# A change to a kernel

A Trainium2 kernel in raw Bass. Each change is traced through the code before it is run; then its result is given, and at the end why.

## The inputs

From the reference program:

~~~python
kernel_name = 'mk_xattn_seq_d1_seqx_r2_6139e0'
~~~

The reference program's inputs, by name, type and shape:

~~~text
x: float32 [4, 1024, 512]
ctx_1024: float32 [4, 1024, 512]
L0_xattn_qkv_w: float32 [1536, 512]
L0_xattn_sa_out_w: float32 [512, 512]
L0_xattn_sa_out_b: float32 [512]
L0_xattn_r_w1: float32 [128, 512]
L0_xattn_r_b1: float32 [128]
L0_xattn_r_w2: float32 [1, 128]
L0_xattn_r_b2: float32 [1]
L0_xattn_ca_in_w: float32 [1536, 512]
L0_xattn_ca_in_b: float32 [1536]
L0_xattn_ca_out_w: float32 [512, 512]
L0_xattn_ca_out_b: float32 [512]
L0_xattn_ff_w1: float32 [2048, 512]
L0_xattn_ff_b1: float32 [2048]
L0_xattn_ff_w2: float32 [512, 2048]
L0_xattn_ff_b2: float32 [512]
L0_xattn_n1_g: float32 [512]
L0_xattn_n1_b: float32 [512]
L0_xattn_n2_g: float32 [512]
L0_xattn_n2_b: float32 [512]
L0_xattn_n3_g: float32 [512]
L0_xattn_n3_b: float32 [512]
~~~

## The kernel

This version passes the check below. Parts that the changes do not touch are left out, as marked.

~~~python
import math
from collections import namedtuple
from contextlib import ExitStack
import concourse.bass as bass
from concourse import mybir
ALU = mybir.AluOpType
ACT = mybir.ActivationFunctionType
AX = mybir.AxisListType
F32 = mybir.dt.float32
F32R = mybir.dt.float32r
BF16 = mybir.dt.bfloat16
P = 128
B, S, D = 4, 1024, 512
# ... lines 14 to 21 left out
HALVES = S // TOK
# ... lines 23 to 31 left out
KB = 1024
SET_AT = (0, 36 * KB, 72 * KB)
PROBS_AT = 108 * KB
# ... lines 35 to 638 left out
            dve.tensor_tensor(x, self.ring[:, self.mix_seq(i, u) % self.RING, :], x, ALU.add).then_inc(self.joined, 1)
            dve.wait_ge(self.joined, n + 1)
            dve.bn_stats(self.stats[:, u, :], x).then_inc(self.measured, 1)
        def aggregate(i):
            dve.wait_ge(self.measured, (i + 1) * SUB)
            for u in range(SUB):
                last = dve.bn_aggr(self.mv[:, u, :], self.stats[:, u, :])
            last.then_inc(self.aggregated, 1)
            dve.wait_ge(self.aggregated, i + 1)
            dve.tensor_scalar_add(self.var[:], self.mv[:, :, 1], EPS).then_inc(self.var_ready, 1)
        def norm(i):
            dve.wait_ge(self.rstd_ready, i + 1)
            if i >= 1:
                dve.wait_ge(self.turned, i * KC)
            for u in range(SUB):
                last = dve.tensor_scalar(self.xn[:, u, :], self.x[:, i % 2, u, :], self.mv[:, u, 0:1],
                                         self.rstd[:, u:u + 1], ALU.subtract, ALU.mult)
            last.then_inc(self.normed, 1)
        def turn(i, c):
            dve.wait_ge(self.turned_out, 2 * (i * KC + c + 1))
            dve.tensor_tensor(self.x_lo[:, c, :], self.xt[:, c, :], self.x_hi[:, c, :].bitcast(F32),
                              ALU.subtract).then_inc(self.x_lo_done, 1)
        dve.tensor_scalar(self.scaled_bias[:], self.q_bias[:], self.chans[0][1], None, ALU.mult).then_inc(self.bias_scaled, 1)
        for u in range(KC):
            dve.wait_ge(self.w_hi_done, u + 1)
            dve.tensor_tensor(self.pieces[u][2], self.pieces[u][3], self.pieces[u][1].bitcast(F32),
                              ALU.subtract).then_inc(self.ow_lo_done, 1)
        self.order(mix, aggregate, norm, turn, lambda i, k: None, beside)
    def tensor(self, pe, beside):
        def bank_free(seq):
            was = seq - self.RING
            mixes = [self.mix_seq(i, u) for i in range(TILES) for u in range(SUB)]
            if was in mixes:
                pe.wait_ge(self.joined, mixes.index(was) + 1)
            elif was >= 0:
                pe.wait_ge(self.hi_ready, was - sum(m < was for m in mixes) + 1)
        def mix(i, u):
            seq, cols = self.mix_seq(i, u), slice(u * P, (u + 1) * P)
            bank_free(seq)
            for c in range(KC):
                if i == 0 and u == 0:
                    pe.wait_ge(self.ow_lo_done, c + 1)
                if u == 0:
                    pe.wait_ge(self.o_lo_done, i * KC + c + 1)
                last = three(pe, self.ring[:, seq % self.RING, :],
                             [(self.o_hi[:, i % 2, c, cols], self.o_lo[:, i % 2, c, cols], self.w_hi[:, 0, c, :],
                               self.w_lo[:, 0, c, :])], c == 0, c == KC - 1)
            last.then_inc(self.filled, 1)
        def turn(i, c):
            n = i * KC + c
            if c == 0:
                pe.wait_ge(self.normed, i + 1)
            if n >= 2:
                pe.wait_ge(self.turned_out, 2 * (n - 1))
            for u in range(SUB):
                last = pe.transpose(self.tr[:, c % 2, u * P:(u + 1) * P], self.xn[:, u, c * P:(c + 1) * P], self.ident[:])
            last.then_inc(self.turned, 1)
        def chan(i, k):
            seq, cols = self.chan_seq(i, k), slice(k * P, (k + 1) * P)
            bank_free(seq)
            if i == 0 and k == 0:
                pe.wait_ge(self.w_lo_done, KC)
            for c in range(KC):
                if k == 0:
                    pe.wait_ge(self.x_lo_done, i * KC + c + 1)
                last = three(pe, self.ring[:, seq % self.RING, :],
                             [(self.w_hi[:, 1, c, cols], self.w_lo[:, 1, c, cols], self.x_hi[:, c, :], self.x_lo[:, c, :])],
                             c == 0, c == KC - 1)
            last.then_inc(self.filled, 1)
        self.order(mix, lambda i: None, lambda i: None, turn, chan, beside)
Programs = namedtuple("Programs", "sync scalar gpsimd vector tensor early_units stored set_left half_left left")
def attention(place, tag, sem, ident, q_hi, q_lo, k_hi, k_lo, v, out, vacated, keep=None, mask_qk=None,
              narrow=False):
    causal = keep is not None
    MAX_ROW = AUG + 1 if causal else AUG
    ROWS = MAX_ROW + 2
    steps = [(h, t, max(0, t * P - h * TOK) if causal else 0) for h in range(HALVES)
             for t in range((h + 1) * TOK // P if causal else KT)]
    last_step = {h: max(n for n, st in enumerate(steps) if st[0] == h) for h in range(HALVES)}
    NS, NBLOCKS = len(steps), len(steps) * HG
# ... lines 719 to 732 stand in the diff
        return k in rests and not (n == N - 1 and k in direct)
    NF, NR = 5, 5
    def home(n, k):
        if k in firsts:
            return (n * len(firsts) + firsts.index(k)) % NF
        return NF + (n * len(rests) + rests.index(k)) % NR
    BANKS = 3
    turns = [("scores", b) for b in range(HG)]
    for n in range(N):
        for k in range(NS):
            for j in range(HG):
                if n * NBLOCKS + (k + 1) * HG + j < N * NBLOCKS:
                    turns.append(("scores", n * NBLOCKS + (k + 1) * HG + j))
                if j == VISIT_HEAD:
                    turns += [("sums", (n - sum_at[h] // NS) * HALVES + h) for h in range(HALVES)
                              if sum_at[h] % NS == k and n >= sum_at[h] // NS]
    turns.append(("sums", N * HALVES - 1))
    turn_of = {what: r for r, what in enumerate(turns)}
    bank_at = lambda what, number: turn_of[what, number] % BANKS
    START = TURN * HG + TURN_HEAD
    busy = [0.0] * NS
    busy[TURN] += 0.6
    for h in range(HALVES):
        busy[(last_step[h] + LATE + 1) % NS] += 0.7
        busy[(sum_at[h] + 1) % NS] += 1.7
    free = []
    for at in range(NBLOCKS):
        k, j = divmod((START + at) % NBLOCKS, HG)
        step_us = 0.3 + 3.1 * (TOK - steps[k][2]) / TOK
        free.append(max(0.1, step_us - busy[k]) / 2 if j in (0, 1) else 0)
    slot_of, acc = [], 0.0
    unit_size = [0.15 + 0.133 * ((u % KT) + 1 if causal else KT) for u in range(UNITS)]
    for u in range(UNITS):
        x, at = acc / sum(unit_size) * sum(free), 0
        while x >= free[at]:
            x -= free[at]
            at += 1
        slot_of.append(START + at - NBLOCKS)
        acc += unit_size[u]
    if not causal:
        slots = []
        for k in range(NS):
            beside = [j for h in range(HALVES) for j in ((0, 1, 2) if sum_at[h] % NS == k else
                                                         (0,) if (sum_at[h] + 1) % NS == k else ())]
            slots += [k * HG + j for j in beside or (0, 1)]
        slot_of = sorted(at if at < START else at - NBLOCKS for at in slots)
        assert len(slot_of) == UNITS
    if causal:
        bank_of = [(0, 1, 2, 3, 0, 2, 0, 2)[u % KT] for u in range(UNITS)]
        reach = [(2, 3, 3, 4, 3, 2, 2, 2)[u % KT] for u in range(UNITS)]
    else:
        bank_of, reach = [u % 2 * 2 for u in range(UNITS)], [2] * UNITS
    def unit_bank(n, u):
        return 0 if narrow and n == 0 else bank_of[u]
    def unit_before(n, u):
        if narrow and n == 0:
            return u
        if narrow and n == 1 and u < 2:
            return UNITS
        return n * UNITS + u + 1 - reach[u]
    next_units = [[[u for u in range(UNITS) if slot_of[u] == k * HG + j] for j in range(HG)] for k in range(NS)]
    later_units = [[[u for u in range(UNITS) if slot_of[u] + NBLOCKS == k * HG + j] for j in range(HG)]
                   for k in range(NS)]
    early_units = [u for u in range(UNITS) if slot_of[u] < 0]
    qs = [place(f"{tag}qs{p}", SET_AT[p], [P, HG, S], F32R) for p in range(SETS)]
    ks = [place(f"{tag}ks{p}", SET_AT[p] + 16 * KB, [P, HG, S], F32R) for p in range(SETS)]
    vs = [place(f"{tag}vs{p}", SET_AT[p] + 32 * KB, [P, KT, P]) for p in range(SETS)]
    probs = place(tag + "probs", PROBS_AT, [P, NF + NR, HG, TOK])
    outs = place(tag + "outs", 188 * KB, [P, HALVES, TOK])
    turned_sums = place(tag + "turned_sums", 192 * KB, [P, TOK])
    neg_max = place(tag + "neg_max", SMALL_AT + 256, [P, UNITS])
    max_hi = place(tag + "max_hi", SMALL_AT + 384, [UNITS, P], F32R)
    max_lo = place(tag + "max_lo", SMALL_AT + 896, [UNITS, P], F32R)
    ones = place(tag + "ones", SMALL_AT + 1408, [P, DH])
    inverse = place(tag + "inverse", SMALL_AT + 1536, [P, TOK // 32])
    nat_ps = place.banks(tag + "nat0", 6, 2), place.banks(tag + "nat1", 0, 2)
    st_ps, pv_ps = place.banks(tag + "st", 2, BANKS), place.banks(tag + "pv", 5, 1)[:, 0, :]
    def nat(first, count):
        return nat_ps[first // 2][:, first % 2:first % 2 + count, :]
    rows_set, rows_made, ones_set = sem("rows_set"), sem("rows_made"), sem("ones_set")
# ... lines 813 to 821 left out
    def sync(sp):
# ... lines 823 to 847 left out
        def main(beside=lambda n, k: None):
            if causal:
# ... lines 850 to 864 left out
    def scalar(act):
# ... lines 866 to 877 left out
        def lead(what, arg=None):
            if what == "fill" and causal:
# ... lines 880 to 894 left out
    def gpsimd(pool):
# ... lines 896 to 923 left out
        def main(beside=lambda n, k: None):
            for n in range(N):
                for k in range(NS):
                    for h in range(HALVES):
                        back, at = divmod(sum_at[h] + 3, NS)
# ... lines 929 to 932 left out
                    if n * NS + k >= LATE and added_by_pool(*divmod(n * NS + k - LATE, NS)):
                        add(*divmod(n * NS + k - LATE, NS))
                    beside(n, k)
            for k in range(NS - LATE, NS):
# ... lines 937 to 941 left out
    def vector(dve):
        def copy_outs(n, h):
            dve.wait_ge(weighed, n * NS + last_step[h] + 1)
# ... lines 945 to 949 left out
        def maximum(n, u):
            keys = ((u % KT) + 1) * P if causal else S
# ... lines 952 to 956 left out
            if causal:
# ... lines 958 to 980 left out
        def lead(what, arg=None):
            if what == "fill":
                dve.wait_ge(rows_set, arg + 1)
                if causal:
# ... lines 985 to 992 left out
        def main(beside=lambda n, k: None):
            for n in range(N):
                for k in range(NS):
                    for h in range(HALVES):
                        back, at = divmod(last_step[h] + LATE + 1, NS)
                        if at == k and n >= back:
                            copy_outs(n - back, h)
                        back, at = divmod(sum_at[h] + 1, NS)
# ... lines 1001 to 1015 left out
    def tensor(pe):
# ... lines 1017 to 1024 left out
        def max_scores(n, u):
            p = n % SETS
            j, t = divmod(u, KT)
            keys = (t + 1) * P if causal else S
            banks = 2 if keys > 512 else 1
            width = keys // banks
            rows = AUG + 1 if causal else AUG
            if u == 0:
                kept = KEPT if causal and p == 2 else 0
                pe.wait_ge(loaded[p], ((n // SETS + 1) * LOADS + kept) * 16)
                if not causal and n < SETS:
# ... lines 1036 to 1060 left out
        def weigh(n, k):
# ... lines 1062 to 1067 left out
            for j in range(HG):
                last = pe.matmul(pv_ps[j * DH:(j + 1) * DH, first:TOK], vs[n % SETS][:, t, j * DH:(j + 1) * DH],
                                 probs[:, home(n, k), j, first:TOK],
                                 start=(t == 0), stop=(k == last_step[h]), skip_group_check=True)
            last.then_inc(weighed, 1)
        def sum_up(n, h):
            rests_of = sum(steps[k][0] <= h and added_by_pool(n, k) for k in rests)
            pe.wait_ge(added, n * len(rests) + rests_of)
            bank_free("sums", n * HALVES + h)
            bank = bank_at("sums", n * HALVES + h)
            tiles = firsts_of[h] + [k for k in rests if steps[k][0] == h and not added_by_pool(n, k)]
            for k in tiles:
                first = steps[k][2] if k in rests else 0
                for j in range(HG):
                    last = pe.matmul(st_ps[j * DH:(j + 1) * DH, bank, first:TOK], ones[:],
                                     probs[:, home(n, k), j, first:TOK], start=(k == tiles[0]),
                                     stop=(k == tiles[-1]), skip_group_check=True)
            last.then_inc(summed, 1)
        def lead(what, arg=None):
            if what == "maxima":
                if causal and arg == 0:
                    pe.wait_ge(rows_made, 2 * KEPT)
                max_scores(0, arg)
            elif what == "turn":
                turn_max(0)
            elif what == "early":
                max_scores(1, arg)
            elif what == "start":
                pe.wait_ge(ones_set, 1)
                for j in range(HG):
                    scores(0, 0, j)
        def main(beside=lambda n, k: None):
            for n in range(N):
                for k in range(NS):
                    for j in range(HG):
                        if k + 1 < NS:
                            scores(n, k + 1, j)
                        elif n < N - 1:
                            scores(n + 1, 0, j)
                        if k == TURN and j == PE_TURN_HEAD and n < N - 1:
                            turn_max(n + 1)
                        if n < N - 1:
                            for u in next_units[k][j]:
                                max_scores(n + 1, u)
                        if n < N - 2:
                            for u in later_units[k][j]:
                                max_scores(n + 2, u)
                        if j == VISIT_HEAD:
                            if n * NS + k >= LATE:
                                weigh(*divmod(n * NS + k - LATE, NS))
                            for h in range(HALVES):
                                back, at = divmod(sum_at[h], NS)
                                if at == k and n >= back:
                                    sum_up(n - back, h)
                    beside(n, k)
            for k in range(NS - LATE, NS):
                weigh(N - 1, k)
            sum_up(N - 1, HALVES - 1)
        return lead, main
    def stored(eng, count):
        for h in range(HALVES):
            eng.wait_ge(out_stored[h], 16 * count)
    def set_left(eng, n):
        eng.wait_ge(weighed, (n + 1) * NS)
    def half_left(eng):
        eng.wait_ge(summed, N * HALVES - 1)
    def left(eng):
        eng.wait_ge(weighed, N * NS)
        eng.wait_ge(summed, N * HALVES)
        eng.wait_ge(outs_copied, N * HALVES)
        eng.wait_ge(sums_turned, N * HALVES)
    return Programs(sync, scalar, gpsimd, vector, tensor, early_units, stored, set_left, half_left, left)
def tail(place, sem, ident, o_src, ow, o_b, x_src, ln_g, ln_b, w1, b1, w2, b2, out, o_ready, before):
    NC = FF // P
    LAG, BANKS, HIDS = 2, 4, 2
    AHEAD = 2
    ow_hi, ow_lo = place("m_ow_hi", 36 * KB, [P, KC, D], F32R), place("m_ow_lo", 44 * KB, [P, KC, D], F32R)
    ow_raw = place("m_ow_raw", 44 * KB, [P, KC, D])
    o_hi, o_lo = place("m_o_hi", 52 * KB, [P, KC, TOK], F32R), place("m_o_lo", 60 * KB, [P, KC, TOK], F32R)
    o = place("m_o", 60 * KB, [P, KC, TOK])
    xn = place("m_xn", 52 * KB, [P, SUB, D])
    o_bias, b2_sb = place("m_o_bias", 68 * KB, [P, D]), place("m_b2", 70 * KB, [P, D])
    x = place("m_x", 72 * KB, [P, 2, SUB, D])
    xt_hi, xt_lo = place("m_xt_hi", 88 * KB, [P, KC, TOK], F32R), place("m_xt_lo", 96 * KB, [P, KC, TOK], F32R)
    xt = place("m_xt", 96 * KB, [P, KC, TOK])
    hid_hi, hid_lo = place("m_hid_hi", 104 * KB, [P, HIDS, TOK], F32R), place("m_hid_lo", KEEP_AT, [P, HIDS, TOK], F32R)
    hid = place("m_hid", KEEP_AT, [P, HIDS, TOK])
    chunk_at = [PROBS_AT + h * 8 * KB for h in (1, 2, 0, 3, 4, 5, 6, 7, 8, 9)] + [k * 8 * KB for k in range(4)] + [188 * KB]
    w1_at = chunk_at + [32 * KB]
    w2_at = [at + 4 * KB for at in chunk_at] + [196 * KB]
    w1_hi = [place(f"m_w1_hi{c}", w1_at[c], [P, KC, P], F32R) for c in range(NC)]
    w1_lo = [place(f"m_w1_lo{c}", w1_at[c] + 2 * KB, [P, KC, P], F32R) for c in range(NC)]
    w1_raw = [place(f"m_w1_raw{c}", w1_at[c] + 2 * KB, [P, KC, P]) for c in range(NC)]
    w2_hi = [place(f"m_w2_hi{c}", w2_at[c], [P, D], F32R) for c in range(NC)]
    w2_lo = [place(f"m_w2_lo{c}", w2_at[c] + 2 * KB, [P, D], F32R) for c in range(NC)]
    w2_raw = [place(f"m_w2_raw{c}", w2_at[c] + 2 * KB, [P, D]) for c in range(NC)]
    gb, stats, mv = place("m_gb", SMALL_AT, [P, 2, KC]), place("m_stats", SMALL_AT + 32, [P, SUB, 6]), place("m_mv", SMALL_AT + 128, [P, SUB, 2])
    var, rstd, power = (place("m_var", SMALL_AT + 160, [P, SUB]), place("m_rstd", SMALL_AT + 192, [P, SUB]),
                        place("m_power", SMALL_AT + 224, [P, SUB]))
    b1_sb = place("m_b1", SMALL_AT + 1664, [P, NC])
    rings, o_ps = (place.banks("m_ring0", 6, 2), place.banks("m_ring1", 0, 2)), place.banks("m_o_ps", 2, SUB)
    ow_loaded, ow_hi_done, ow_lo_done = [sem(f"ow_loaded{c}") for c in range(KC)], sem("ow_hi_done"), sem("ow_lo_done")
    w_loaded = [sem(f"w_loaded{k}") for k in range(8)]
    w_hi_done, first_lo_done, w_lo_done = sem("w_hi_done"), sem("first_lo_done"), sem("w_lo_done")
    small_loaded = sem("small_loaded")
    o_loaded, o_hi_done, o_lo_done = sem("o_loaded"), sem("o_hi_done"), sem("o_lo_done")
    x_loaded, biased, mixed, joined = [sem(f"x_loaded{k}") for k in range(2)], sem("biased"), sem("mixed"), sem("joined")
    power_set, measured, aggregated, var_ready, rstd_ready = (sem("power_set"), sem("measured"), sem("aggregated"),
                                                             sem("var_ready"), sem("rstd_ready"))
    normed, turned, turned_out, xt_hi_done, xt_lo_done = (sem("normed"), sem("turned"), sem("turned_out"),
                                                          sem("xt_hi_done"), sem("xt_lo_done"))
    rebiased, h_filled, relu_done = sem("rebiased"), sem("h_filled"), sem("relu_done")
    hid_hi_done, hid_lo_done, multiplied = sem("hid_hi_done"), sem("hid_lo_done"), sem("multiplied")
    summed, stored = sem("summed"), sem("stored")
    pieces = []
    for c in range(NC):
        pieces.append((w1.rearrange("(k p) f -> p k f", p=P)[:, :, c * P:(c + 1) * P], w1_hi[c][:], w1_lo[c][:], w1_raw[c][:]))
        pieces.append((w2[c * P:(c + 1) * P, :], w2_hi[c][:], w2_lo[c][:], w2_raw[c][:]))
    SPLIT_AT, BIAS_AT, MIX_AT, JOIN_AT, NORM_AT, REBIAS_AT = 0, 4, 5, 6, 11, 13
    turns = [("mix", u) for u in range(SUB)] + [("turn", k) for k in range(KC)]
    for i in range(TILES):
        for c in range(NC):
            turns.append(("hidden", i * NC + c))
            if i < TILES - 1 and 0 <= c - MIX_AT < SUB:
                turns.append(("mix", (i + 1) * SUB + c - MIX_AT))
        if i < TILES - 1:
            turns += [("turn", (i + 1) * KC + k) for k in range(KC)]
    turn_of = {what: r for r, what in enumerate(turns)}
    bank_at = lambda what, number: rings[turn_of[what, number] % BANKS // 2][:, turn_of[what, number] % 2, :]
    def sync(sp):
        def load_o(i):
            if i >= 1:
                sp.wait_ge(mixed, i * SUB)
            o_ready(sp, i)
            sp.dma_start(o[:], o_src[i // HALVES, i % HALVES]).then_inc(o_loaded, 16)
        def load_x(i):
            if i >= 2:
                sp.wait_ge(stored, (i - 1) * 16)
            sp.dma_start(x[:, i % 2], x_src[i // HALVES, i % HALVES]).then_inc(x_loaded[i % 2], 16)
        def store(i):
            sp.wait_ge(summed, (i + 1) * SUB)
            sp.dma_start(out[i // HALVES, i % HALVES], x[:, i % 2]).then_inc(stored, 16)
        def load_w(u):
            if u >= len(w_loaded):
                sp.wait_ge(w_loaded[u % 8], 16 * (u // 8))
            sp.dma_start(pieces[u][3], pieces[u][0]).then_inc(w_loaded[u % 8], 16)
        def lead(what, arg=None):
            if what == "load":
                load_o(0)
                for c in range(KC):
                    sp.dma_start(ow_raw[:, c, :], ow[c * P:(c + 1) * P, :]).then_inc(ow_loaded[c], 16)
                for dst, src in ((o_bias[:], o_b.partition_broadcast(P)), (gb[:, 0, :], ln_g), (gb[:, 1, :], ln_b),
                                 (b1_sb[:], b1), (b2_sb[:], b2.partition_broadcast(P))):
                    sp.dma_start(dst, src).then_inc(small_loaded, 16)
            elif what == "tokens":
                load_x(0)
            elif what == "weights":
                for u in range(4):
                    load_w(u)
        def main():
            before.left(sp)
            for u in range(4, len(pieces)):
                if u == 28:
                    before.stored(sp, N)
                load_w(u)
                if u == 8:
                    load_o(1)
                    load_x(1)
            for i in range(TILES):
                if i + 2 < TILES:
                    load_o(i + 2)
# ... lines 1239 to 1786 left out
~~~

## The check

Each version is built for the chip and then run in the instruction-level simulator with its race detector on. The run must end, and the outputs must be finite and agree with the reference within bounds. A version can fail by a data race, a semaphore race, a deadlock, NaN or inf, wrong values, a read of memory that it has not written, or a refusal by the build. The simulator fills memory that was never written with NaN and refuses most reads of bytes that still belong to an earlier tile.

## Change 1, to the kernel above

~~~diff
--- before.py
+++ after.py
@@ -719,14 +719,14 @@
     UNITS = HG * KT
     TURN, TURN_HEAD, PE_TURN_HEAD, TURN_BANK = NS - 3, 2, 2 if causal else 3, 2
     groups = ([(0, 4), (4, 2), (6, 2), (8, 4)] if causal else
-              [(0, 3), (3, 3), (6, 2), (8, 3), (11, 3), (14, 2)])
+              [(0, 4), (4, 4), (8, 3), (11, 3), (14, 2)])
     firsts = [k for k, _ in groups]
     rests = [k for k in range(NS) if k not in firsts]
     group_of = [max(g for g, k0 in enumerate(firsts) if k0 <= k) for k in range(NS)]
     firsts_of = {h: [k for k in firsts if steps[k][0] == h] for h in range(HALVES)}
     LATE = 1 if causal else 0
     diagonal = [causal and t * P >= h * TOK for h, t, _ in steps]
-    sum_at = {h: last_step[h] + LATE + 3 for h in range(HALVES)}
+    sum_at = {h: last_step[h] + (LATE + 3 if causal else 4) for h in range(HALVES)}
     VISIT_HEAD = 2
     direct = [k for k in range(NS - LATE - 1, NS) if k in rests]
     def added_by_pool(n, k):
~~~

### Trace

1. Hunk line one: non-causal `groups` goes from six entries to five, so `firsts` goes from [0,3,6,8,11,14] to [0,4,8,11,14] and `rests` from 10 tiles to 11. This touches `home`, the slots of `probs`, the counts on `added`, and the tile lists of `sum_up`. Hunk line two: non-causal `sum_at` goes from `last_step + 3` to `last_step + 4`. This touches `turns` (the `st` banks), `slot_of`, and the visits at `sum_at`, `sum_at + 1` and `sum_at + 3`. The causal values stay as they were.

2. Shapes. S=1024 and TOK=512 give HALVES=2 and KT=8, hence NS=16. `probs` is [P, 10, HG, TOK] with HG*TOK*4 = 8 KiB per slot for HG=4. D=512 in column groups of 128 and B=4 give N=16. `last_step` is {0:7, 1:15}. The new groups cover 0-3, 4-7, 8-10, 11-13 and 14-15, and none crosses the boundary at 8.

3. Do the sum visits stay consistent? `sum_at` is {0:11, 1:19}. PE sums half 0 at k=11 of the same n and half 1 at k=3 of n+1; the last comes from `sum_up(N - 1, HALVES - 1)`. `turns` uses `sum_at[h] % NS == k and n >= sum_at[h] // NS`, the same condition as PE's `divmod`. DVE visits fall at k=12 and k=4, Pool visits at k=14 and k=6, each later than the sum it follows. The `st` bank order follows the issue order.

4. Does the assertion on units hold? k=11 and k=3 give three slots each, k=12 and k=4 one each, and the other twelve two each: 6+2+24 = 32 = UNITS. START = 13*4+2 = 54; the slots at or above it are 56, 57, 60 and 61, so four early units remain, as with the old `sum_at`. The one-slot step still follows the sum step, and the sums bank, needed again three turns later at k=12 j=1, has no second unit ahead of it. No cycle shows here.

5. Are the `added` counts right? `rests_of` is 6 for half 0 (1,2,3,5,6,7) and 11 for half 1. For n=15 the direct tile 15 is excluded, giving 10, and `tiles` takes it in. These expressions follow `rests`, so they agree.

6. Slots of firsts: `(n * len(firsts) + firsts.index(k)) % NF` with NF=5. At n=0 and every other n, k=0,4,8,11,14 take slots 0,1,2,3,4. Tile (n,8) reuses the slot of (n-1,8), whose sum PE issues at k=3 of n, ahead of it. There is no circular need inside attention; Act's own waits are left out.

7. Who else uses these bytes? `tail` places its weights at `chunk_at = [PROBS_AT + h * 8 * KB for h in (1, 2, 0, 3, ...)]`. Chunk 0 lies in slot 1 and chunk 1 in slot 2. The lead "weights" runs `load_w(u)` for u in 0..3, that is, w1 and w2 of chunks 0 and 1, at +2 KiB and +6 KiB of each slot. Only pieces from 4 on stand after `before.left(sp)`.

8. When do slots 1 and 2 become free? The early gate offered is `half_left`: `eng.wait_ge(summed, N * HALVES - 1)`, which is 31, met by the half 0 sum of n=15. In the old plan n=15 starts at 90, so firsts 0,3,6 held slots 0,1,2 and 14 took slot 0 again. Half 0's sum therefore released exactly 1 and 2, which explains the order (1, 2, 0, ...). In the causal plan (four firsts, n=15 starts at 60) slot 1 holds tile 4 of half 1, so that order suits the non-causal attention.

9. New plan at n=15: 75 % 5 = 0, so half 0 holds slots 0 and 1 only, and slot 2 holds tile 8 of half 1. After `summed` reaches 31, the last `sum_up(15, 1)` still reads `probs[:, home(15, 8), ...]` in slot 2, and that matmul comes only after k=15. The DMA of pieces 2 and 3 into `w1_raw[1]` and `w2_raw[1]` may land before or during that read. The Trainium skill's page on DMA says ordering comes from completion semaphores; 31 does not cover this read.

10. The caller that places `half_left` before "weights" is left out. The printed `half_left` and chunk order fit only that use; a wait on 32 would close the question but is not shown.

11. Weighing: the groups, counts and banks agree, while the tail's fixed slot list no longer matches the freed slots. The forecast is an unordered DMA write into `probs` slot 2 against PE's last sum, reported as a data race; wrong sums or a read of another tile's data would be the consequence.

Verdict before the run: it fails with a data race (chance of passing: 12 in 100).

### Result

The version failed with a data race.

~~~text
RaceCondition: Single-core race (core 0)
WRITE(m_w1_raw1_13639) without proper synchronization with prior op WRITE(e_probs_13582) which is Pool instruction #746, but this WRITE is only synchronized with Pool instructions through #742. The current op is SDMA packets on HWDGE queue of SP (qSPDynamicHW) engines 0,1,2,3,4,5,6,7,8,9,10,11,12,13,14,15 (#773 on engine 0).
Prior Instruction I-18450 :  PL TensorTensor wait:S[l_e_added]>=172 out=[dt.float32@e_probs_13582_set+4096:[[20480, 128], [1, 2048]]] in=[dt.float32@e_probs_13582_set+4096:[[20480, 128], [1, 2048]], dt.float32@e_probs_13582_set+14336:[[20480, 128], [1, 2048]]] op=AluOpType.add  update:S[l_e_added]++1
Current Instruction I-14163 :  SP DMACopy out=[dt.float32@m_w1_raw1_13639_set:[[512, 128], [128, 4], [1, 128]]] in=[dt.float32@in_ff_w1_set+128:[[2048, 128], [262144, 4], [1, 128]]] queue=qSPDynamicHW mode=Copy oob_is_err=True cce_op=AluOpType.bypass single_packet=False ant_dge_precooked=True  update:S[l_m_w_loaded2]+=16
~~~

## Trying a fix

Step 9 found it. `m_w1_raw1` is piece 2, in slot 2. Offset 4096 is 2 × 2048 elements, slot 2 again; the Pool add waiting for 172 = 15 × 11 + 7 adds tile 10 into tile 8. `chunk_at` must begin with the slots half 0 frees, 0 and 1.

~~~diff
--- before.py
+++ after.py
@@ -1153,5 +1153,5 @@
     hid_hi, hid_lo = place("m_hid_hi", 104 * KB, [P, HIDS, TOK], F32R), place("m_hid_lo", KEEP_AT, [P, HIDS, TOK], F32R)
     hid = place("m_hid", KEEP_AT, [P, HIDS, TOK])
-    chunk_at = [PROBS_AT + h * 8 * KB for h in (1, 2, 0, 3, 4, 5, 6, 7, 8, 9)] + [k * 8 * KB for k in range(4)] + [188 * KB]
+    chunk_at = [PROBS_AT + h * 8 * KB for h in (0, 1, 2, 3, 4, 5, 6, 7, 8, 9)] + [k * 8 * KB for k in range(4)] + [188 * KB]
     w1_at = chunk_at + [32 * KB]
     w2_at = [at + 4 * KB for at in chunk_at] + [196 * KB]
~~~

At n=15, tiles 0 and 4 sit in slots 0 and 1 and no later tile takes them, so the half 0 sum that brings `summed` to 31 ends their use. Slot 2 becomes chunk 2, pieces 4 and 5, loaded after `before.left(sp)`. The same slots are permuted, so no space is added. The remaining risks are a left-out line that relies on the old order and a second race hidden by this first one, for instance in the moved sum visits. Chance of passing: 87 in 100.

The patched version passed the check.

The pass confirms that, with chunks 0 and 1 in the slots half 0 frees, the early loads no longer meet Pool's add; it was not run on a chip. The patch cures the fault: it adds no wait, keeps the new groups and the early loading, and gives up nothing of the change. The tuple in `chunk_at` is still written by hand and may need the same mending after another change of `groups`. The left-out lines were tested only through this check.

## Why change 1 failed

The deciding rule is in the message: a DMA write must be ordered after the last access to the bytes it replaces. Of Pool's adds, `half_left` covers only those that half 0's last sum waited for, `added` 15 * 11 + 6 = 171, so Pool's next adds are not covered, and neither is the last `sum_up`, which comes after the counted one. Before the change, the order `(1, 2, 0, ...)` named two slots that half 0 had released. A chip could be harmed (not run): the last `sum_up` reads slot 2 after k=15, with weights possibly in it.

The trace in hindsight. Steps 8 and 9 decided it: the slots of the old and new plans at n=15 hold, and piece 2 is the DMA in the message. One detail missed: step 11 forecasts the race "against PE's last sum", while the reported pair is that DMA and a Pool add into the same slot. Step 9 likewise follows only PE's read, although that read is uncovered too. Step 10 rests on the left-out caller of `half_left`; the message confirms that no full wait stood there, and the patched version passed without one.

To carry over. When a change alters how many ring slots a stage uses per item, recompute which slots its last item frees at each partial wait. Compare them with any later stage that lists those slots by number and loads before the full release.
